# A change to a kernel

A Trainium2 kernel in raw Bass. Each change is traced through the code before it is run; then its result is given, and at the end why.

## The inputs

The reference program's inputs, by name, type and shape:

~~~text
x: float32 [2, 2048, 512]
cond_1024: float32 [2, 512]
L0_cond_Wx: float32 [512, 512]
L0_cond_Wh: float32 [512, 512]
L0_cond_b: float32 [512]
L0_ffn_w1: float32 [2048, 512]
L0_ffn_b1: float32 [2048]
L0_ffn_w2: float32 [512, 2048]
L0_ffn_b2: float32 [512]
~~~

## The kernel

This version passes the check below. Parts that the changes do not touch are left out, as marked.

~~~python
from contextlib import ExitStack
import concourse.bass as bass
from concourse import mybir
ALU = mybir.AluOpType
ACT = mybir.ActivationFunctionType
F32 = mybir.dt.float32
BF16 = mybir.dt.bfloat16
F16 = mybir.dt.float16
U16 = mybir.dt.uint16
I16 = mybir.dt.int16
I32 = mybir.dt.int32
AX_X = mybir.AxisListType.X
AX_XY = mybir.AxisListType.XY
P = 128
BATCH, T, D, F = 2, 2048, 512, 2048
KT = D // P
FT = F // P
COLS = P
CHUNKS = COLS // BATCH
STEPS = T // CHUNKS
SEAM = COLS - BATCH
GUESS = 20
FIXED = 12
assert FIXED % 4 == 0 and STEPS % 2 == 0
F16_BOUND = 60000.0
LEFT_OUT = 2.0 ** -11
WH_SCALE = 256.0
SEAM_TOL = 2.0 ** -17
GTOK = 512
NTOK = BATCH * T
GROUPS = NTOK // GTOK
SLOTS_PER_GROUP = GTOK // COLS
FIRST_GROUP = (STEPS - GUESS) // SLOTS_PER_GROUP
assert FIRST_GROUP * SLOTS_PER_GROUP == STEPS - GUESS == FIXED
X_ORDER = tuple((i + FIRST_GROUP) % GROUPS for i in range(GROUPS))
KEPT, SPILL = 4, 3
LAST = 4
HELD = (8, 9, 10, 11)
PLACE = {0: 0, 1: 1, 2: 2, 3: 3, 5: 0, 6: 1, 7: 2}
SPILLED = (5, 6, 7)
TURNS = (5, 6, 7, 3, 0, 1, 2, LAST)
def tokens(g):
    return (g + FIRST_GROUP) % GROUPS
STORED_AT = {5: 0, 6: 3, 7: 0, 3: 3, 0: 0, 1: 1, 2: 2}
Q_SLOT = (0, 1, 2, 3, 6, 5, 4, 7)
AHEAD = 2
assert GROUPS == KEPT + SPILL + 1
QUARTERS = 4
PAIRS = FT // 2
ACC_RING = 4
LATE = 12
EPS = 1e-8
ROUND = 1.5 * 2.0 ** 23
ACT_MAX = 255.0
W_MIN, W_MAX = -128.0, 127.0
LOWEST = -1.0e30
BITS_UNIT = 2.0 ** -24
HQ_RING = 8
OWN = (3, 7, 11, 15)
Y_RING = KT
TOGETHER = 3
IDLE_START = 7
IDLE_STATES = (3, 1, 1)
IDLE_HIDDEN = 9
IDLE_BANK = 7
STAT_LINKS = 6
def rnn_ffn_program(nc, xT, h0T, wx, wh, bT, w1, b1T, w2, b2T, ident, yT):
    with ExitStack() as ctx:
        def sb(name, shape, dt):
            return ctx.enter_context(nc.sbuf_tensor(name, shape, dt))
        def sem(name):
            return ctx.enter_context(nc.semaphore(name))
        arena_words = (STEPS * KT * COLS + (1 + STEPS) * D + FT * GTOK
                       + HQ_RING * GTOK // 2 + GTOK)
        arena = sb("arena", [P, arena_words], F32)
        def part(at, words, dtype=F32):
            area = arena[:, at:at + words]
            return area if dtype == F32 else area.bitcast(dtype)
        xw_words = STEPS * KT * COLS
        xw_area = part(0, xw_words)
        xw = xw_area.rearrange("p (s k c) -> p s k c", s=STEPS, k=KT)
        q_words = GROUPS * KT * GTOK // 2
        q_ints = part(0, q_words, U16).rearrange("p (g k t) -> p g k t", g=GROUPS, k=KT)
        q = part(0, q_words, F16).rearrange("p (g k t) -> p g k t", g=GROUPS, k=KT)
        states_flat = part(xw_words, (1 + STEPS) * D)
        states = states_flat.rearrange("p (s k c) -> p s k c", k=KT, c=COLS)
        x_in = states_flat[:, D:D + KT * NTOK].rearrange("p (g k t) -> p g k t", g=GROUPS, k=KT)
        work = xw_words + (1 + STEPS) * D
        fixed_words = FIXED * KT * COLS
        fixed_flat = part(work, fixed_words)
        fixed = fixed_flat.rearrange("p (s k c) -> p s k c", k=KT, c=COLS)
        wx_sb = part(work, 2048).rearrange("p (k n) -> p k n", k=KT)
        w_in = part(work + 2048, 4096).rearrange("p (a n) -> p a n", a=2)
        assert fixed_words == 2048 + 4096
        after_fixed = work + fixed_words
        wh_sb = part(after_fixed, 2048).rearrange("p (k n) -> p k n", k=KT)
        wh_high = part(after_fixed + 2048, 1024, F16).rearrange("p (k n) -> p k n", k=KT)
        guess = part(after_fixed + 3072, 512, F16).rearrange("p (a k c) -> p a k c", a=2, k=KT)
        error = guess
        idle_in = part(after_fixed + 3584, GTOK // 2, BF16)
        seam_diff = part(after_fixed + 3584, 512).rearrange("p (k c) -> p k c", k=KT)
        keep_words = FT * GTOK
        keep_at = xw_words + D - keep_words
        assert keep_at + KEPT * keep_words == work + keep_words
        keep_flat = part(keep_at, KEPT * keep_words)
        keep = keep_flat.rearrange("p (g f t) -> p g f t", g=KEPT, f=FT)
        rings = work + keep_words
        hidden = part(rings, HQ_RING * GTOK // 2, U16).rearrange("p (r t) -> p r t", r=HQ_RING)
        hq = part(rings, HQ_RING * GTOK // 2, F16).rearrange("p (r t) -> p r t", r=HQ_RING)
        q_first_ints = part(rings, KT * GTOK // 2, U16).rearrange("p (k t) -> p k t", k=KT)
        q_first = part(rings, KT * GTOK // 2, F16).rearrange("p (k t) -> p k t", k=KT)
        u_own = part(rings + HQ_RING * GTOK // 2, GTOK, I16).rearrange(
            "p (r t) -> p r t", r=2)
        last_tiles = FT - len(HELD)
        last_keep = part(0, last_tiles * GTOK).rearrange("p (f t) -> p f t", f=last_tiles)
        xb = part(last_tiles * GTOK, KT * GTOK).rearrange("p (k t) -> p k t", k=KT)
        y_scaled = part((last_tiles + KT) * GTOK, GTOK)
        assert (last_tiles + KT + 1) * GTOK <= keep_at
        assert Q_SLOT[LAST] * KT * GTOK // 2 >= last_tiles * GTOK
        w1t = sb("w1t", [P, KT, F], F16)
        w2t = sb("w2t", [P, FT, D], F16)
        w1_ints = w2t
        x_done = x_in[:, X_ORDER[0]:X_ORDER[0] + 2]
        assert X_ORDER[1] == X_ORDER[0] + 1
        w2_ints = x_done.bitcast(F16).rearrange("p g k t -> p (g k t)").rearrange(
            "p (i f) -> p i f", i=KT)
        def last_at(f):
            return f if f < HELD[0] else f - len(HELD)
        def last_source(f):
            return bank[:, f % 8, :] if f in HELD else last_keep[:, last_at(f), :]
        spill = nc.dram_tensor("spill", (SPILL, P, keep_words), F32, kind="Internal").ap()
        id32 = sb("id32", [P, P], F32)
        ones = sb("ones", [1, P], F32)
        b_sb = sb("b_sb", [P, KT], F32)
        b1_sb = sb("b1_sb", [P, FT], F32)
        b2_sb = sb("b2_sb", [P, KT], F32)
        w1_absmax = sb("w1_absmax", [P, FT], F32)
        w1_scale = sb("w1_scale", [P, FT], F32)
        w1_inv = sb("w1_inv", [P, FT], F32)
        w2_absmax = sb("w2_absmax", [P, KT], F32)
        w2_scale = sb("w2_scale", [P, KT], F32)
        w2_inv = sb("w2_inv", [P, KT], F32)
        slot_max = sb("slot_max", [P, 2 + STEPS], F32)
        seam_max = sb("seam_max", [P, 4], F32)
        wh_max = sb("wh_max", [P, 1], F32)
        error_max = sb("error_max", [P, 1], F32)
        stat = sb("stat", [P, 1], F32)
        stat_row = sb("stat_row", [1, 1], F32)
        seam_over = sb("seam_over", [P, 4], F32)
        ones_col = sb("ones_col", [P, 1], F32)
        redo_flag = sb("redo_flag", [1, 1], I32)
        s_in = sb("s_in", [P, 1], F32)
        s_in_inv = sb("s_in_inv", [P, 1], F32)
        s_hid = sb("s_hid", [P, 1], F32)
        s_hid_inv = sb("s_hid_inv", [P, 1], F32)
        acc_max = sb("acc_max", [P, GROUPS, FT], F32)
        acc_top = sb("acc_top", [P, FT], F32)
        s1 = sb("s1", [P, FT], F32)
        s1_inv = sb("s1_inv", [P, FT], F32)
        s1_bits = sb("s1_bits", [P, FT], F32)
        late_max = sb("late_max", [P, FT - LATE], F32)
        hid_parts = sb("hid_parts", [P, 1 + FT - LATE], F32)
        bq1 = sb("bq1", [P, FT], F32)
        t1 = sb("t1", [P, FT], F32)
        scale1 = sb("scale1", [P, FT], F32)
        bias1 = sb("bias1", [P, FT], F32)
        s2 = sb("s2", [P, KT], F32)
        s2_inv = sb("s2_inv", [P, KT], F32)
        s2_bits = sb("s2_bits", [P, KT], F32)
        bq2 = sb("bq2", [P, KT], F32)
        t2 = sb("t2", [P, KT], F32)
        bank = ctx.enter_context(nc.psum_tensor("bank", [P, 8, 512], F32))
        wx_in = [sem(f"wx_in{k}") for k in range(KT)]
        x0_in = [sem(f"x0_in{k}") for k in range(KT)]
        wh_in = sem("wh_in")
        h0_in = sem("h0_in")
        small_in = sem("small_in")
        b12_in = sem("b12_in")
        x_landed = [sem(f"x_landed{i}") for i in range(2)]
        w_landed = [sem(f"w_landed{i}") for i in range(2)]
        w_in_free = sem("w_in_free")
        idle_set = sem("idle_set")
        ones_set = sem("ones_set")
        wh_link = sem("wh_link")
        wh_split = sem("wh_split")
        w_link = sem("w_link")
        w_int_ready = sem("w_int_ready")
        w1_turned = sem("w1_turned")
        w2_turned = sem("w2_turned")
        xw_acc = sem("xw_acc")
        xw_free = sem("xw_free")
        bits_set = sem("bits_set")
        guess_laid = sem("guess_laid")
        guess_z = sem("guess_z")
        guess_ready = sem("guess_ready")
        z_ready = sem("z_ready")
        sum_ready = sem("sum_ready")
        state_ready = sem("state_ready")
        fixed_laid = sem("fixed_laid")
        fixed_z = sem("fixed_z")
        fixed_ready = sem("fixed_ready")
        error_ready = sem("error_ready")
        error_link = sem("error_link")
        fixed_copied = sem("fixed_copied")
        seams_moved = sem("seams_moved")
        stat_link = sem("stat_link")
        stat_ready = sem("stat_ready")
        stat_turned = sem("stat_turned")
        row_ready = sem("row_ready")
        stat_spread = sem("stat_spread")
        seams_judged = sem("seams_judged")
        seams_counted = sem("seams_counted")
        q_again = sem("q_again")
        flag_ready = sem("flag_ready")
        flag_seen = sem("flag_seen")
        repair_begun = sem("repair_begun")
        sc_link = sem("sc_link")
        q_ready = sem("q_ready")
        acc_ready = sem("acc_ready")
        half_ready = sem("half_ready")
        acc_seen = sem("acc_seen")
        acc_kept = sem("acc_kept")
        kept_seen = sem("kept_seen")
        spilled = [sem(f"spilled{n}") for n in range(QUARTERS)]
        fetched = [sem(f"fetched{n}") for n in range(QUARTERS)]
        hid_ready = sem("hid_ready")
        hid_turned = sem("hid_turned")
        hid_row = sem("hid_row")
# ... lines 229 to 247 left out
        def load_flag(engine):
            return engine.value_load(redo_flag[:, :], min_val=0, max_val=P)
        def while_seams_differ(engine, flag, repair, then=lambda: None):
            with engine.If(flag != 0):
                with engine.Fori(1, CHUNKS) as r:
                    again = load_flag(engine)
                    with engine.If(again != 0):
                        repair(r)
                then()
# ... lines 257 to 264 left out
            def load_x(i, par, first=False):
                if not first:
                    sp.wait_ge(x_landed[par], (i - 2) * 8 if par == 0 else (i - 1) * 8)
                nc.sync.dma_start(x_in[:, X_ORDER[i]], xT_v[X_ORDER[i]]).then_inc(x_landed[par], 16)
            def load_w(g, par, piece):
                sp.wait_ge(w_in_free, g + 1)
                nc.sync.dma_start(*piece).then_inc(w_landed[par], 16)
            def w1_piece(i, par):
                return w_in[:, par, :].rearrange("p (a d) -> p a d", a=4), w1_v[i]
# ... lines 274 to 303 left out
            def fetch(s, quarters):
                sp.wait_ge(relu_ready, (s + 1) * (FT - len(OWN)))
                sp.wait_ge(own_rounded, (s + 1) * len(OWN))
                for n in quarters:
                    sp.wait_ge(spilled[n], 16 * SPILL)
                    if s > 0:
                        sp.wait_ge(fetched[n], 16 * s)
                    at = PLACE[SPILLED[s]] * keep_words + n * piece
                    nc.sync.dma_start(keep_flat[:, at:at + piece],
                                      spill[s, :, n * piece:(n + 1) * piece]).then_inc(fetched[n], 16)
            def store(g):
                for d in range(KT):
                    sp.wait_ge(y_ready, Y_RING + g * KT + d + 1)
                    nc.sync.dma_start(yT_v[tokens(g), d], xb[:, d]).then_inc(y_stored[d], 16)
            def load_again(g):
                for d in range(KT):
                    sp.wait_ge(y_stored[d], g * 16)
                    nc.sync.dma_start(xb[:, d], xTk_v[tokens(g), d]).then_inc(xb_landed[d], 16)
# ... lines 322 to 348 left out
        def _(pe):
# ... lines 350 to 354 left out
            def idle_products(n, at, weights, source):
                for _ in range(n):
                    nc.tensor.matmul(bank[:, at, :], weights, source, start=True, stop=True)
            pe.wait_ge(idle_set, 1)
            idle_products(IDLE_START, 7, idle_in[:, 0:P], idle_in)
            def x_product(i, j, k):
                return nc.tensor.matmul(bank[:, j, :], wx_sb[:, k, j * P:(j + 1) * P],
                                        x_in[:, X_ORDER[i], k, :], start=(k == 0),
                                        stop=(k == KT - 1))
            def guess_bank(s, j):
                return bank[:, 4 + 2 * (s % 2) + j // 2, (j % 2) * COLS:(j % 2) * COLS + SEAM]
            def guess_step(s):
                n = s - (STEPS - GUESS)
                pe.wait_ge(guess_laid, n)
                for j in range(KT):
                    for k in range(KT):
                        if j == 0 and k % 2 == 0:
                            pe.wait_ge(guess_ready, 2 * (n - 1) + k // 2 + 1)
                        mm = nc.tensor.matmul(guess_bank(s, j), wh_high[:, k, j * P:(j + 1) * P],
                                              guess[:, (n - 1) % 2, k, 0:SEAM], start=False,
                                              stop=(k == KT - 1), skip_group_check=True)
                    if j % 2 == 1:
                        mm.then_inc(guess_z, 1)
# ... lines 378 to 391 left out
            def main_pass(first):
                with pe.Fori(0, STEPS // 2) as half:
                    s = half * 2
                    for par in range(2):
                        if par == 1:
                            pe.wait_ge(xw_free, KT + GROUPS * KT)
                        products(first + s + par, 4 - 4 * par, lambda k: states[:, s + par, k, :])
            def fix_step(t):
                at, par = 4 * (t % 2), (t - 1) % 2
                def add(j, k):
                    return nc.tensor.matmul(bank[:, at + j, BATCH:COLS],
                                            wh_high[:, k, j * P:(j + 1) * P],
                                            error[:, par, k, 0:SEAM], start=False,
                                            stop=(k == KT - 1), skip_group_check=True)
# ... lines 406 to 442 left out
            def spread_stat(n, meanwhile=lambda: None):
                pe.wait_ge(stat_ready, n + 1)
                nc.tensor.transpose(bank[0:1, 0, 0:P], stat[:, :], id32[:, :]).then_inc(stat_turned, 1)
                meanwhile()
                pe.wait_ge(row_ready, n + 1)
                nc.tensor.matmul(bank[:, 1, 0:1], ones[:, :], stat_row[:, :], start=True,
                                 stop=True).then_inc(stat_spread, 1)
            def count_seams(n, width):
                pe.wait_ge(seams_judged, n + 1)
                nc.tensor.matmul(bank[0:1, 2, 0:width], ones_col[:, :], seam_over[:, 0:width],
                                 start=True, stop=True).then_inc(seams_counted, 1)
# ... lines 454 to 462 left out
            def keep_going(n):
                idle_products(n, IDLE_BANK, w1t[:, 0, 0:P], w1t[:, 0, 0:GTOK])
# ... lines 465 to 468 left out
            count_seams(0, 4)
            pe.wait_ge(flag_ready, 1)
            def repair(r):
                pe.wait_ge(seams_moved, r)
                pe.sem_inc(repair_begun, 1)
                main_pass(r * STEPS)
                spread_stat(r)
                count_seams(r, 2)
                pe.wait_ge(flag_ready, r + 1)
                pe.sem_inc(flag_seen, 1)
            while_seams_differ(pe, load_flag(pe), repair,
# ... lines 480 to 513 left out
            def second_product(g, f, d):
                return nc.tensor.matmul(bank[:, 4 + d, :], w2t[:, f, d * P:(d + 1) * P],
                                        hq[:, f % HQ_RING, :], start=(f == 0), stop=(f == FT - 1))
            def wait_hidden(g, f):
                mine = sum(o < f for o in OWN)
                if f in OWN:
                    pe.wait_ge(own_ready, g * len(OWN) + mine + 1)
                else:
                    pe.wait_ge(relu_ready, g * (FT - len(OWN)) + f - mine + 1)
            def opening_products(g):
                for f in range(2):
                    wait_hidden(g, f)
                    for d in range(KT - 1):
                        if f == 0:
                            pe.wait_ge(y_ready, g * KT + d + 1)
                        second_product(g, f, d)
                pe.wait_ge(y_half, g + 1)
                for f in range(2):
                    second_product(g, f, KT - 1).then_inc(hq_used, 1)
            def last_products(g):
                for d in range(KT):
                    for f in range(FT - TOGETHER, FT):
                        if d == 0:
                            wait_hidden(g, f)
                        mm = second_product(g, f, d)
                        if d == KT - 1:
                            mm.then_inc(hq_used, 1)
                    if d < KT - 1:
                        mm.then_inc(y_acc, 1)
            def second_products(g):
                opening_products(g)
                for f in range(2, FT - TOGETHER):
                    wait_hidden(g, f)
                    for d in range(KT):
                        mm = second_product(g, f, d)
                    mm.then_inc(hq_used, 1)
                last_products(g)
# ... lines 551 to 553 left out
        def _(act):
# ... lines 555 to 558 left out
            def evacuate_tile(i, j):
                act.wait_ge(xw_acc, i * KT + j + 1)
                dst = xw_area.rearrange("p (g s k c) -> p g s k c", g=GROUPS, k=KT, c=COLS)
                nc.scalar.activation(dst[:, X_ORDER[i], :, j, :],
                                     bank[:, j, :].rearrange("p (s c) -> p s c", c=COLS),
                                     ACT.Identity, bias=b_sb[:, j:j + 1]).then_inc(xw_free, 1)
            def guess_pair(s, a):
                at = 4 + 2 * (s % 2) + a
                return bank[:, at, 0:2 * COLS].rearrange("p (k c) -> p k c", k=2)[:, :, 0:SEAM]
            def lay_guess(s):
                n = s - (STEPS - GUESS)
                if n > 2:
                    act.wait_ge(guess_ready, 2 * (n - 2) + 2)
                at = 4 + 2 * (s % 2)
                laid = bank[:, at:at + 2, 0:2 * COLS].rearrange("p a (k c) -> p a k c", k=2)
                src = xw[:, s].rearrange("p (a k) c -> p a k c", a=2)
                nc.scalar.activation(laid[:, :, :, 0:SEAM], src[:, :, :, 0:SEAM], ACT.Identity,
                                     scale=WH_SCALE).then_inc(guess_laid, 1)
            def guess_tanh(s):
                n = s - (STEPS - GUESS)
                for a in range(2):
                    act.wait_ge(guess_z, 2 * (n - 1) + a + 1)
                    if s < STEPS - 1:
                        nc.scalar.activation(guess[:, n % 2, 2 * a:2 * a + 2, 0:SEAM],
                                             guess_pair(s, a), ACT.Tanh,
                                             scale=1.0 / WH_SCALE).then_inc(guess_ready, 1)
                        continue
                    for j in range(2 * a, 2 * a + 2):
                        nc.scalar.activation(states[:, 0, j, BATCH:COLS], guess_pair(s, a)[:, j % 2],
                                             ACT.Tanh, scale=1.0 / WH_SCALE).then_inc(state_ready, 1)
# ... lines 589 to 608 left out
            def exact_tanh(n, src, dst):
                for j in range(KT):
                    act.wait_ge(sum_ready, n * KT + j + 1)
                    nc.scalar.activation(dst(j), src(j), ACT.Tanh).then_inc(state_ready, 1)
            def early_steps(first):
                with act.Fori(0, FIXED // 2) as half:
                    s = half * 2
                    for par in range(2):
                        exact_tanh(first + s + par, lambda j: fixed[:, s + par, j, :],
                                   lambda j: states[:, s + par + 1, j, :])
            def late_step(first, s, par):
                exact_tanh(first + s, lambda j: bank[:, 4 - 4 * par + j, 0:COLS],
                           lambda j: states[:, s + 1, j, :])
            def lay_fixed(t):
                at = 4 * (t % 2)
                if t > 2:
                    act.wait_ge(fixed_ready, 2 * (t - 2))
                else:
                    act.wait_ge(state_ready, (STEPS - 2 + t) * KT + KT)
                nc.scalar.activation(bank[:, at:at + KT, 0:COLS], fixed[:, t - 1], ACT.Identity,
                                     scale=WH_SCALE).then_inc(fixed_laid, 1)
            def fix_tanh(t):
                at = 4 * (t % 2)
                for a in range(2):
                    act.wait_ge(fixed_z, 2 * (t - 1) + a + 1)
                    nc.scalar.activation(fixed[:, t - 1, 2 * a:2 * a + 2, :],
                                         bank[:, at + 2 * a:at + 2 * a + 2, 0:COLS], ACT.Tanh,
                                         scale=1.0 / WH_SCALE).then_inc(fixed_ready, 1)
# ... lines 637 to 644 left out
            for t in range(1, FIXED + 1):
                fix_tanh(t)
                if t + 2 <= FIXED:
                    lay_fixed(t + 2)
            act.wait_ge(flag_ready, 1)
            def repair(r):
                early_steps(r * STEPS)
                with act.Fori(FIXED // 2, STEPS // 2) as half:
                    for par in range(2):
                        late_step(r * STEPS, half * 2 + par, par)
                act.wait_ge(flag_ready, r + 1)
                act.sem_inc(flag_seen, 1)
            while_seams_differ(act, load_flag(act), repair)
# ... lines 658 to 674 left out
                f = 2 * pair
                if f not in HELD:
                    act.wait_ge(acc_ready, (GROUPS - 1) * PAIRS + pair + 1)
                    if f > HELD[-1]:
                        act.wait_ge(acc_seen, pair - HELD[0] // 2 + 1)
                    nc.scalar.copy(last_keep[:, last_at(f):last_at(f) + 2, :],
                                   bank[:, f % 8:f % 8 + 2, :]).then_inc(acc_kept, 1)
            act.wait_ge(scales1_ready, 1)
            def relu(g, f, src):
                act.wait_ge(hq_used, g * FT + f + 1)
                nc.scalar.activation(hidden[:, f % HQ_RING, :], src, ACT.Relu,
                                     bias=bias1[:, f:f + 1],
                                     scale=scale1[:, f:f + 1]).then_inc(relu_ready, 1)
            def scale_output(g):
                d = KT - 1
                act.wait_ge(hq_used, HQ_RING + g * FT + FT)
                act.wait_ge(y_ready, Y_RING + g * KT)
                nc.scalar.mul(y_scaled[:, :], bank[:, 4 + d, :],
                              s2_bits[:, d:d + 1]).then_inc(y_half, 1)
            def relus(g, source, fetches=None, first=False):
                for f in range(FT):
                    if f == 4 and not first:
                        scale_output(g - 1)
                    if fetches is not None and f % (FT // QUARTERS) == 0:
                        act.wait_ge(fetched[f * QUARTERS // FT], fetches * 16)
                    if f not in OWN:
                        relu(g, f, source(f))
            relus(0, lambda f: keep[:, 0, f, :], first=True)
            act.wait_ge(scales2_ready, 1)
            with act.Fori(1, LAST) as g:
                relus(g, lambda f: keep[:, g, f, :])
            relus(LAST, last_source)
            with act.Fori(SPILLED[0], GROUPS) as g:
                relus(g, lambda f: keep[:, g - SPILLED[0], f, :], fetches=g - (SPILLED[0] - 1))
        @block.vector
        def _(dve):
            def linked(ins, link, value):
                ins.then_inc(link, 1)
                dve.wait_ge(link, value)
            nc.vector.memset(idle_in, 0.0).then_inc(idle_set, 1)
            dve.sem_inc(w_in_free, 2)
            W_LINKS = 6
            def integers(g, par, scales, inverses, absmax, first, n, ints):
                dve.wait_ge(w_landed[par], g * 8 + (16 - 8 * par))
                src = w_in[:, par, :].rearrange("p (a d) -> p a d", a=n)
                cols = bass.ds(first, n)
                linked(nc.vector.tensor_reduce(absmax[:, cols], src, AX_X, ALU.max,
                                               apply_absolute_value=True), w_link, g * W_LINKS + 1)
                linked(nc.vector.tensor_scalar(scales[:, cols], absmax[:, cols], EPS, 1.0 / W_MAX,
                                               ALU.max, ALU.mult), w_link, g * W_LINKS + 2)
                linked(nc.vector.reciprocal(inverses[:, cols], scales[:, cols]), w_link,
                       g * W_LINKS + 3)
                for a in range(n):
                    last = nc.vector.tensor_scalar(src[:, a, :], src[:, a, :],
                                                   inverses[:, bass.ds(first + a, 1)], ROUND,
                                                   ALU.mult, ALU.add)
                linked(last, w_link, g * W_LINKS + 4)
                flat = w_in[:, par, :]
                linked(nc.vector.tensor_scalar(flat, flat, ROUND + W_MIN, ROUND + W_MAX,
                                               ALU.max, ALU.min), w_link, g * W_LINKS + 5)
                linked(nc.vector.tensor_scalar(ints, flat, ROUND, None, ALU.subtract), w_link,
                       g * W_LINKS + 6)
                dve.sem_inc(w_int_ready, 1)
                dve.sem_inc(w_in_free, 1)
            with dve.Fori(0, 2) as half:
                i = half * 2
                for par in range(2):
                    first = (i + par) * 4
                    integers(i + par, par, w1_scale, w1_inv, w1_absmax, first, 4,
                             w1_ints[:, bass.ds(first, 4), :].rearrange("p a d -> p (a d)"))
            dve.wait_ge(wh_in, 16)
            linked(nc.vector.tensor_scalar(wh_high[:, :, :], wh_sb[:, :, :], WH_SCALE, F16_BOUND,
                                           ALU.mult, ALU.min), wh_link, 1)
            nc.vector.tensor_scalar(wh_high[:, :, :], wh_high[:, :, :], -F16_BOUND, None,
                                    ALU.max).then_inc(wh_split, 1)
            linked(nc.vector.tensor_reduce(wh_max[:, :], wh_sb[:, :, :], AX_XY, ALU.max,
                                           apply_absolute_value=True), wh_link, 2)
            nc.vector.tensor_scalar(seam_max[:, 0:1], wh_max[:, :], F16_BOUND / WH_SCALE, None,
                                    ALU.is_gt)
            dve.wait_ge(xw_acc, 2 * KT)
            with dve.Fori(2, 4) as half:
                i = half * 2
                for par in range(2):
                    tile = i + par - 4
                    integers(i + par, par, w2_scale, w2_inv, w2_absmax, tile, 1,
                             w2_ints[:, bass.ds(tile, 1), :].rearrange("p a f -> p (a f)"))
            def add_early(n, at, s):
                for j in range(KT):
                    dve.wait_ge(z_ready, n * KT + j + 1)
                    nc.vector.tensor_tensor(fixed[:, s, j, :], bank[:, at + j, 0:COLS], xw[:, s, j, :],
                                            ALU.add).then_inc(sum_ready, 1)
            def add_late(n, at, s):
                for j in range(KT):
                    z = bank[:, at + j, 0:COLS]
                    dve.wait_ge(z_ready, n * KT + j + 1)
                    nc.vector.tensor_tensor(z, z, xw[:, s, j, :], ALU.add).then_inc(sum_ready, 1)
            def largest_of(n, s):
                dve.wait_ge(state_ready, n * KT + KT)
                nc.vector.tensor_reduce(slot_max[:, bass.ds(s, 1)], states[:, s, :, :], AX_XY, ALU.max)
            def early_steps(first, largest):
                with dve.Fori(0, FIXED // 2) as half:
                    s = half * 2
                    for par in range(2):
                        add_early(first + s + par, 4 - 4 * par, s + par)
                        if largest:
                            largest_of(first + s + par, s + par)
            def late_steps(first):
                with dve.Fori(FIXED // 2, STEPS // 2) as half:
                    s = half * 2
                    for par in range(2):
                        add_late(first + s + par, 4 - 4 * par, s + par)
                        largest_of(first + s + par, s + par)
            def first_errors():
                for a in range(2):
                    dve.wait_ge(state_ready, STEPS * KT + 2 * a + 2)
                    nc.vector.tensor_tensor(error[:, 0, 2 * a:2 * a + 2, 0:SEAM],
                                            states[:, STEPS, 2 * a:2 * a + 2, 0:SEAM],
                                            states[:, 0, 2 * a:2 * a + 2, BATCH:COLS],
                                            ALU.subtract).then_inc(error_ready, 1)
                dve.wait_ge(error_ready, 2)
                linked(nc.vector.tensor_reduce(error_max[:, :], error[:, 0, :, 0:SEAM], AX_XY, ALU.max,
                                               apply_absolute_value=True), error_link, 1)
                nc.vector.tensor_scalar(seam_max[:, 1:2], error_max[:, :], LEFT_OUT, None, ALU.mult)
            def fix_pair(t, a):
                dve.wait_ge(fixed_ready, 2 * (t - 1) + a + 1)
                nc.vector.tensor_tensor(error[:, t % 2, 2 * a:2 * a + 2, 0:SEAM],
                                        fixed[:, t - 1, 2 * a:2 * a + 2, BATCH:COLS],
                                        states[:, t, 2 * a:2 * a + 2, BATCH:COLS],
                                        ALU.subtract).then_inc(error_ready, 1)
            def fixes():
                first_errors()
                for t in range(1, FIXED):
                    for a in range(2):
                        fix_pair(t, a)
                    nc.vector.tensor_reduce(slot_max[:, t:t + 1], fixed[:, t - 1, :, :], AX_XY, ALU.max)
                    if t == 1:
                        nc.vector.tensor_reduce(slot_max[:, STEPS:STEPS + 1], states[:, STEPS, :, :],
                                                AX_XY, ALU.max)
                for a in range(2):
                    if a == 0:
                        fix_pair(FIXED, a)
                    else:
                        dve.wait_ge(fixed_ready, 2 * FIXED)
                    slot = (FIXED, STEPS + 1)[a]
                    nc.vector.tensor_reduce(slot_max[:, slot:slot + 1],
                                            fixed[:, FIXED - 1, 2 * a:2 * a + 2, :], AX_XY,
                                            ALU.max).then_inc(error_link, 1)
                    if a == 0:
                        last_seam(a)
            def last_seam(a):
                dve.wait_ge(error_ready, 2 * FIXED + a + 1)
                nc.vector.tensor_reduce(seam_max[:, 2 + a:3 + a],
                                        error[:, FIXED % 2, 2 * a:2 * a + 2, 0:SEAM], AX_XY, ALU.max,
                                        apply_absolute_value=True).then_inc(error_link, 1)
            dve.wait_ge(xw_free, KT + GROUPS * KT)
            early_steps(0, False)
            late_steps(0)
            fixes()
            def largest_state():
                nc.vector.tensor_reduce(stat[:, :], slot_max[:, 1:STEPS + 2], AX_X,
                                        ALU.max).then_inc(stat_ready, 1)
            def judge_seams(width):
                nc.vector.tensor_scalar(seam_over[:, 0:width], seam_max[:, 0:width], SEAM_TOL, None,
                                        ALU.is_gt).then_inc(seams_judged, 1)
            def largest_row(n):
                dve.wait_ge(stat_turned, n + 1)
                nc.vector.tensor_reduce(stat_row[:, :], bank[0:1, 0, 0:P], AX_X,
                                        ALU.max).then_inc(row_ready, 1)
            def state_scale(n):
                dve.wait_ge(stat_spread, n + 1)
                linked(nc.vector.tensor_scalar(s_in[:, :], bank[:, 1, 0:1], EPS, 1.0 / ACT_MAX,
                                               ALU.max, ALU.mult), stat_link, n * STAT_LINKS + 1)
                linked(nc.vector.reciprocal(s_in_inv[:, :], s_in[:, :]), stat_link,
                       n * STAT_LINKS + 2)
            def raise_flag(n, width):
                dve.wait_ge(seams_counted, n + 1)
                nc.vector.tensor_reduce(redo_flag[:, :], bank[0:1, 2, 0:width], AX_X,
                                        ALU.max).then_inc(flag_ready, 1)
            def check_seams(r):
                base = r * STAT_LINKS - 4
                done = (r + 1) * (STEPS * KT) + KT
                def largest(lo, hi, i):
                    nc.vector.tensor_reduce(slot_max[:, STEPS + i:STEPS + i + 1],
                                            states[:, STEPS, lo:hi, :], AX_XY, ALU.max)
                    linked(nc.vector.tensor_tensor(seam_diff[:, lo:hi, 0:SEAM],
                                                   states[:, STEPS, lo:hi, 0:SEAM],
                                                   states[:, 0, lo:hi, BATCH:COLS], ALU.subtract),
                           stat_link, base + 2 * i + 1)
                    linked(nc.vector.tensor_reduce(seam_max[:, i:i + 1], seam_diff[:, lo:hi, 0:SEAM],
                                                   AX_XY, ALU.max, apply_absolute_value=True),
                           stat_link, base + 2 * i + 2)
                dve.wait_ge(state_ready, done - 1)
                largest(0, KT - 1, 0)
                dve.wait_ge(state_ready, done)
                largest(KT - 1, KT, 1)
                largest_state()
                judge_seams(2)
                largest_row(r)
                state_scale(r)
                raise_flag(r, 2)
            def group_states(g):
                at = tokens(g) * (KT * GTOK)
                if tokens(g) < FIRST_GROUP:
                    group = fixed_flat[:, at:at + KT * GTOK]
                else:
                    group = states_flat[:, at + D:at + D + KT * GTOK]
                return group.rearrange("p (s k c) -> p k s c", k=KT, c=COLS)
            def quantise_first(ready):
                for k in range(KT):
                    nc.vector.tensor_scalar(
                        q_first_ints[:, k, :].rearrange("p (s c) -> p s c", c=COLS),
                        group_states(TURNS[0])[:, k], s_in_inv[:, :], 0.0, ALU.mult,
                        ALU.max).then_inc(ready, 1)
            dve.wait_ge(error_link, 4)
            largest_state()
            fix_pair(FIXED, 1)
            largest_row(0)
            last_seam(1)
            dve.wait_ge(error_link, 5)
            judge_seams(4)
            state_scale(0)
            raise_flag(0, 4)
            quantise_first(q_ready)
            dve.wait_ge(flag_ready, 1)
            def repair(r):
                nc.vector.tensor_copy(states[:, 0, :, BATCH:COLS],
                                      states[:, STEPS, :, 0:SEAM]).then_inc(seams_moved, 1)
                dve.wait_ge(seams_moved, r)
                dve.sem_inc(repair_begun, 1)
                early_steps(r * STEPS, True)
                late_steps(r * STEPS)
                nc.vector.tensor_copy(fixed[:, :, :, :], states[:, 1:FIXED + 1, :, :]).then_inc(
                    fixed_copied, 1)
                dve.wait_ge(fixed_copied, r)
                check_seams(r)
                dve.sem_inc(flag_seen, 1)
            while_seams_differ(dve, load_flag(dve), repair, lambda: quantise_first(q_again))
            count = [0]
            def chain(ins):
                count[0] += 1
                linked(ins, sc_link, count[0])
            def bias_steps(b, s_inv, t):
                chain(nc.vector.tensor_tensor(t[:, :], b[:, :], s_inv[:, :], ALU.mult))
                chain(nc.vector.tensor_scalar(t[:, :], t[:, :], ROUND, None, ALU.add))
                chain(nc.vector.tensor_scalar(t[:, :], t[:, :], ROUND, None, ALU.subtract))
            def quantised_bias(bq, b, s, t):
                chain(nc.vector.tensor_tensor(t[:, :], t[:, :], s[:, :], ALU.mult))
                chain(nc.vector.tensor_tensor(t[:, :], t[:, :], b[:, :], ALU.subtract))
                chain(nc.vector.tensor_tensor(bq[:, :], b[:, :], t[:, :], ALU.add))
            def early_scales():
                chain(nc.vector.tensor_scalar(s1[:, :], w1_scale[:, :], s_in[:, :], None, ALU.mult))
                chain(nc.vector.reciprocal(s1_inv[:, :], s1[:, :]))
                chain(nc.vector.tensor_scalar(s1_bits[:, :], s1[:, :], 1.0 / BITS_UNIT, None,
                                              ALU.mult))
                bias_steps(b1_sb, s1_inv, t1)
                quantised_bias(bq1, b1_sb, s1, t1)
            def quantise(turn):
                states_of = group_states(TURNS[turn])
                for k in range(KT):
                    out = q_ints[:, Q_SLOT[TURNS[turn]], k, :].rearrange("p (s c) -> p s c", c=COLS)
                    last = nc.vector.tensor_scalar(out, states_of[:, k], s_in_inv[:, :], 0.0,
                                                   ALU.mult, ALU.max)
                last.then_inc(q_ready, 1)
            nc.vector.memset(acc_max[:, LAST, LATE:FT], LOWEST)
            for turn in range(1, AHEAD):
                quantise(turn)
            for turn, g in enumerate(TURNS):
                if turn + AHEAD < GROUPS:
                    quantise(turn + AHEAD)
                for pair in range(LATE // 2 if g == LAST else PAIRS):
                    f = 2 * pair
                    if g == LAST and f >= HELD[0]:
                        dve.wait_ge(acc_ready, turn * PAIRS + pair + 1)
                        source, seen = bank[:, f % 8:f % 8 + 2, :], acc_seen
                    else:
                        dve.wait_ge(acc_kept, ACC_RING + turn * PAIRS + pair + 1)
                        if g == LAST:
                            source = last_keep[:, last_at(f):last_at(f) + 2, :]
                        else:
                            source = keep[:, STORED_AT[g], f:f + 2, :]
                        seen = kept_seen
                    nc.vector.tensor_reduce(acc_max[:, g, f:f + 2], source, AX_X,
                                            ALU.max).then_inc(seen, 1)
                if turn == GROUPS - AHEAD:
                    dve.wait_ge(b12_in, 32)
                    early_scales()
            dve.wait_ge(kept_seen, GROUPS * PAIRS - (PAIRS - HELD[0] // 2))
            dve.wait_ge(acc_seen, (LATE - HELD[0]) // 2)
            chain(nc.vector.tensor_reduce(acc_top[:, :],
                                          acc_max[:, :, :].rearrange("p g f -> p f g"), AX_X,
                                          ALU.max))
            chain(nc.vector.tensor_tensor(acc_top[:, :], acc_top[:, :], s1_bits[:, :], ALU.mult))
            chain(nc.vector.tensor_tensor(acc_top[:, :], acc_top[:, :], bq1[:, :], ALU.add))
            nc.vector.tensor_reduce(hid_parts[:, 0:1], acc_top[:, :], AX_X, ALU.max)
            for f, width in ((LATE, 2), (LATE + 2, 1), (LATE + 3, 1)):
                if f == FT - 2:
                    dve.wait_ge(half_ready, 1)
                else:
                    dve.wait_ge(acc_ready, (GROUPS - 1) * PAIRS + f // 2 + 1)
                last = nc.vector.tensor_reduce(late_max[:, f - LATE:f - LATE + width],
                                               bank[:, f % 8:f % 8 + width, :], AX_X, ALU.max)
                if f != FT - 2:
                    last.then_inc(acc_seen, 1)
            dve.wait_ge(acc_seen, PAIRS - HELD[0] // 2)
            chain(nc.vector.tensor_tensor(late_max[:, :], late_max[:, :], s1_bits[:, LATE:FT],
                                          ALU.mult))
            chain(nc.vector.tensor_tensor(hid_parts[:, 1:1 + FT - LATE], late_max[:, :],
                                          bq1[:, LATE:FT], ALU.add))
            nc.vector.tensor_reduce(s_hid[:, :], hid_parts[:, :], AX_X, ALU.max).then_inc(hid_ready, 1)
            dve.wait_ge(hid_turned, 1)
            nc.vector.tensor_reduce(stat_row[:, 0:1], bank[0:1, 4, 0:P], AX_X,
                                    ALU.max).then_inc(hid_row, 1)
            dve.wait_ge(hid_spread, 1)
            chain(nc.vector.tensor_scalar(s_hid[:, :], bank[:, 4, P:P + 1], EPS, 1.0 / ACT_MAX, ALU.max,
                                          ALU.mult))
            chain(nc.vector.reciprocal(s_hid_inv[:, :], s_hid[:, :]))
            nc.vector.tensor_scalar(scale1[:, :], s1_bits[:, :], s_hid_inv[:, :], None, ALU.mult)
            nc.vector.tensor_scalar(bias1[:, :], bq1[:, :], s_hid_inv[:, :], None,
                                    ALU.mult).then_inc(scales1_ready, 1)
            def output(g, tiles, last=False):
                for d in tiles:
                    dve.wait_ge(xb_ready, g * KT + d + 1)
                    if d == KT - 1 and not last:
                        dve.wait_ge(y_half, 1 + g + 1)
                        nc.vector.tensor_tensor(xb[:, d], y_scaled[:, :], xb[:, d],
                                                ALU.add).then_inc(y_ready, 1)
                        continue
                    if d < KT - 1:
                        dve.wait_ge(y_acc, g * (KT - 1) + d + 1)
                    else:
                        dve.wait_ge(hq_used, HQ_RING + g * FT + FT)
                    nc.vector.scalar_tensor_tensor(
                        out=xb[:, d], in0=bank[:, 4 + d, :], scalar=s2_bits[:, d:d + 1],
                        in1=xb[:, d], op0=ALU.mult, op1=ALU.add).then_inc(y_ready, 1)
            def hidden_integers(g, f, source, first=False):
                mine = sum(o < f for o in OWN)
                r = u_own[:, mine % 2, :]
                if not (first and mine < 2):
                    dve.wait_ge(own_ready, g * len(OWN) + mine - 1)
                nc.vector.tensor_scalar(r, source(f), scale1[:, f:f + 1], bias1[:, f:f + 1],
                                        ALU.mult, ALU.add).then_inc(own_rounded, 1)
                dve.wait_ge(own_rounded, g * len(OWN) + mine + 1)
                dve.wait_ge(hq_used, g * FT + f + 1)
                nc.vector.tensor_scalar(hidden[:, f % HQ_RING, :], r, 0.0, ACT_MAX, ALU.max,
                                        ALU.min).then_inc(own_ready, 1)
            def hidden_group(g, source, fetches=None):
                for f in range(FT):
                    if f == 1:
                        output(g - 1, range(KT - 1))
                    if f == 3:
                        output(g - 1, range(KT - 1, KT))
                    if fetches is not None and f in OWN:
                        dve.wait_ge(fetched[f * QUARTERS // FT], fetches * 16)
                    if f in OWN:
                        hidden_integers(g, f, source)
            chain(nc.vector.tensor_scalar(s2[:, :], w2_scale[:, :], s_hid[:, :], None, ALU.mult))
            chain(nc.vector.reciprocal(s2_inv[:, :], s2[:, :]))
            chain(nc.vector.tensor_scalar(s2_bits[:, :], s2[:, :], 1.0 / BITS_UNIT, None, ALU.mult))
            bias_steps(b2_sb, s2_inv, t2)
            for f in range(FT):
                if f == 5:
                    quantised_bias(bq2, b2_sb, s2, t2)
                    dve.sem_inc(scales2_ready, 1)
                if f in OWN:
                    hidden_integers(0, f, lambda f: keep[:, 0, f, :], first=True)
            with dve.Fori(1, LAST) as g:
                hidden_group(g, lambda f: keep[:, g, f, :])
            hidden_group(LAST, last_source)
            with dve.Fori(SPILLED[0], GROUPS) as g:
                hidden_group(g, lambda f: keep[:, g - SPILLED[0], f, :],
                             fetches=g - (SPILLED[0] - 1))
            output(GROUPS - 1, range(KT), last=True)
def kernel(**inputs):
    import numpy as np
    import concourse.bacc as bacc
    from concourse.bass_utils import run_bass_kernel_spmd
    def steps_first(a):
        a = np.asarray(a).reshape(BATCH, CHUNKS, STEPS, D)
        return np.ascontiguousarray(a.transpose(3, 2, 1, 0).reshape(D, NTOK))
    def by_partition(a, tiles):
        return np.ascontiguousarray(np.asarray(a).reshape(tiles, P).T)
    h0 = np.asarray(inputs["cond_1024"]).T.reshape(KT, P, BATCH).transpose(1, 0, 2)
    arrays = {
        "x_t": steps_first(inputs["x"]),
        "h0_t": np.ascontiguousarray(h0),
        "wx": np.ascontiguousarray(inputs["L0_cond_Wx"]),
        "wh": np.ascontiguousarray(inputs["L0_cond_Wh"]),
        "b_t": by_partition(inputs["L0_cond_b"], KT),
        "w1": np.ascontiguousarray(inputs["L0_ffn_w1"]),
        "b1_t": by_partition(inputs["L0_ffn_b1"], FT),
        "w2": np.ascontiguousarray(inputs["L0_ffn_w2"]),
        "b2_t": by_partition(inputs["L0_ffn_b2"], KT),
        "identity": np.eye(P, dtype=np.float32),
    }
    nc = bacc.Bacc("TRN2", target_bir_lowering=False, num_devices=1)
    args = [nc.dram_tensor(name, a.shape, mybir.dt.from_np(a.dtype), kind="ExternalInput").ap()
            for name, a in arrays.items()]
    y_t = nc.dram_tensor("y_t", (D, NTOK), F32, kind="ExternalOutput").ap()
    rnn_ffn_program(nc, *args, y_t)
    result = run_bass_kernel_spmd(nc, [arrays], core_ids=[0])
    y = result.results[0]["y_t"].reshape(D, STEPS, CHUNKS, BATCH).transpose(3, 2, 1, 0)
    return np.ascontiguousarray(y.reshape(BATCH, T, D))
~~~

## The check

Each version is built for the chip and then run in the instruction-level simulator with its race detector on. The run must end, and the outputs must be finite and agree with the reference within bounds. A version can fail by a data race, a semaphore race, a deadlock, NaN or inf, wrong values, a read of memory that it has not written, or a refusal by the build. The simulator fills memory that was never written with NaN and refuses most reads of bytes that still belong to an earlier tile. The race detector takes semaphore waits and drains, with what follows from them, as order. Queue order serves between TensorE's matmuls and transposes, except in the row-tile case below; on another engine it does not order a compute instruction's write after an earlier compute instruction's read, whatever the distance. It also counts as data races, when nothing orders them, two engines on one PSUM bank and 32-partition quadrant, reads included; two matmuls from different row tiles of one tiling mode into one bank and quadrant; and two Pool instructions in which different Q7 cores both read or both write the same 16 partitions, the cores being counted from each operand's start partition. A wait on an engine's compute instruction covers its earlier compute instructions. Most reads of SBUF or PSUM bytes last written under another tensor's name are refused, padding included.

## Change 1, to the kernel above

~~~diff
--- before.py
+++ after.py
@@ -25,7 +25,7 @@
 F16_BOUND = 60000.0
 LEFT_OUT = 2.0 ** -11
 WH_SCALE = 256.0
-SEAM_TOL = 2.0 ** -17
+SEAM_TOL = 2.0 ** -20
 GTOK = 512
 NTOK = BATCH * T
 GROUPS = NTOK // GTOK
~~~

### Trace

1. The diff has one hunk. `SEAM_TOL` goes from 2^-17 (7.63e-6) to 2^-20 (9.54e-7). Its only printed use is the immediate in `judge_seams`: `nc.vector.tensor_scalar(seam_over[:, 0:width], seam_max[:, 0:width], SEAM_TOL, None, ALU.is_gt)`. No shape, buffer, bank, semaphore count or index uses it.

2. Operand legality. The Trainium skill's VectorE page gives an fp32 immediate as a scalar operand, and 2^-20 is exact in fp32. `seam_max` columns 0 to 3 are still written by the `wh_max` comparison, `first_errors` and `last_seam` for a = 0 and 1. `dve.wait_ge(error_link, 5)` stands before `judge_seams(4)`. This closes.

3. What does the value decide? `seam_over` goes through `count_seams(0, 4)` to bank 2, `raise_flag(0, 4)` writes `redo_flag`, and `while_seams_differ` branches on it.
   - Column 0 holds 0 or 1, so its verdict is unchanged.
   - Column 1 is `error_max * LEFT_OUT`; the limit on `error_max` falls from 2^-6 to 2^-9 (1.95e-3).
   - Columns 2 and 3 hold the largest change at step 12; their limit falls to 9.54e-7.

4. Does the flag now rise? The guess uses fp16 weights and states, each rounded by up to about 2^-12 relative, so a first error under 2^-9 is plausible. An assumed 7e-4 shrinking by 0.5 a step for 12 steps is 1.7e-7, below the limit; at 0.6 it is 1.5e-6, above it. The inputs are not printed, so both branches have to be followed.

5. Flag zero: no repair, and the same instructions run as in the passing version. Values are identical.

6. Flag nonzero, r = 1. DVE copies `states[:, STEPS, :, 0:SEAM]` into slot 0 and waits `seams_moved` ≥ 1. That wait also covers the earlier `quantise_first(q_ready)` reads of `fixed` before `add_early` overwrites it. PE waits `seams_moved`, then runs `main_pass(32)`. `q_first` lies at `work + 8192`, which is `after_fixed + 2048`: the `wh_high` words. `wh_high` appears in the guess and fix code; the body of `products` is left out, so its weight operand is not asserted here.

7. Counts in the repair. `state_ready` stands at 4 + 128 = 132 after the first pass. For r = 1, `done` = 2*128 + 4 = 260, which is 132 plus 128 new tanh increments. At r = 2 it is 388, and at r = 63 it is 8196. `largest_of(32, 0)` waits 132 and `largest_of(63, 31)` waits 256. All can be met.

8. `stat_link`: `state_scale(0)` uses 1 and 2. At r = 1 base is 2, `largest` uses 3 to 6, and `state_scale(1)` uses 7 and 8. At r = 2 base is 8, giving 9 to 14. Six per turn agrees with `STAT_LINKS`. `stat_ready`, `row_ready`, `stat_spread` and `seams_counted` each gain one per turn against `n + 1`.

9. Can ACT or PE read an old flag? Both carry `wait_ge(flag_ready, r + 1)` before the next `load_flag`. Can DVE overwrite the flag before those loads? Its write in turn r depends on PE's `seams_counted` and ACT's `state_ready` of that turn, both issued after their loads. This closes for those engines.

10. DVE itself: `raise_flag(r, 2)` ends `check_seams`, then `dve.sem_inc(flag_seen, 1)`, then the loop's `load_flag`. No printed `wait_ge(flag_ready, r + 1)` stands between on DVE, unlike `dve.wait_ge(flag_ready, 1)` before the first load. The skill warns that a same-engine read-after-write is not made safe by the pipeline flush. Whether `sem_inc` or `value_load` drains is not shown. This stays an open risk, and only on the repair branch.

11. Does the repair end, with good values? Turn 1 restarts each chunk from a state 32 steps past its guess, so the new seam difference should be near fp32 noise (about 1e-7), below 9.54e-7. At worst `Fori(1, CHUNKS)` stops at 63. Afterwards `fixed` is refreshed from `states[:, 1:FIXED + 1]`, waited by `fixed_copied` ≥ r, and `quantise_first(q_again)` rewrites `q_first`. PE's matching `then` lines are left out. Results would be at least as exact as before.

12. Weighing. A stricter threshold cannot make values worse; it can only send the run into the repair. The riskiest access is DVE's reload of `redo_flag`, reached only if the flag rises; on the path without repair, `dve.wait_ge(flag_ready, 1)` closes the load. Repair counts agree over the first, second and last turns. The forecast is a pass, with a data race on `redo_flag` as the main alternative.

Verdict before the run: it passes the check (chance of passing: 73 in 100).

### Result

The version failed with a data race.

~~~text
RaceCondition: Single-core race (core 0)
READ(redo_flag) without proper synchronization with prior op WRITE(redo_flag) which is DVE instruction #441, but this READ is only synchronized with DVE instructions through #440.
Prior Instruction I-4469 : DVE TensorReduce wait:S[seams_counted]>=R[DVE_tmp_4427] out=[dt.int32@redo_flag_set:[[1, 1], [1, 1]]] in=[dt.float32@bank_set+1024:[[4096, 1], [1, 2]]] op=AluOpType.max axis=AxisListType.X  update:S[flag_ready]++1
Current Instruction I-4114 : DVE TensorLoad out=[R[DVE_tmp_load_redo_flag_4113]] in=[dt.int32@redo_flag_set:[[1, 1], [1, 1]]] 
~~~

## Trying a fix

Step 10 found this fault. DVE's write #441 is `raise_flag(r, 2)`, I-4469; the loop's `load_flag`, I-4114, is ordered only through #440. `dve.wait_ge(flag_ready, r + 1)` at the repair's end supplies the missing order.

~~~diff
--- before.py
+++ after.py
@@ -908,4 +908,5 @@
                 dve.wait_ge(fixed_copied, r)
                 check_seams(r)
+                dve.wait_ge(flag_ready, r + 1)
                 dve.sem_inc(flag_seen, 1)
             while_seams_differ(dve, load_flag(dve), repair, lambda: quantise_first(q_again))
~~~

`flag_ready` is 1 after the first flag and r + 1 after turn r, so the new wait is met by the write just issued and orders it before the next load. It adds no increment and cannot deadlock. PE and ACT already wait for the same count. The remaining risk is a second fault on the repair path, in later turns or in the left-out lines that follow `q_again`. Chance of passing: 85 in 100.

The patched version passed the check.

The run confirms that the added wait closes the reported race and that no second fault appeared on this input's path; the patched version was not run on a chip. It does not show how many repair turns ran. The wait cures the fault and keeps the stricter `SEAM_TOL`. It gives up only DVE's running on past its unfinished flag write. The end of `check_seams`, after `raise_flag(r, 2)`, would serve too.

## Why change 1 failed

The deciding rule is the check's: between DVE instructions such as these, only semaphore waits and drains, with what follows from them, count as order for the reload.

In the passing kernel the same lines stood, protected because the looser tolerance left the flag zero and the `If` was skipped.

A chip is likely harmed: the Trainium skill's PSUM page says the sequencer waits only for dispatch of earlier instructions, not completion, so the load could take the old flag. The old flag is nonzero inside a turn that ran its repair, so where the new flag is zero DVE could run a turn that PE and ACT skip, and hang. Not run on a chip.

The trace in hindsight. Step 10 found the exact pair and the missing wait, then left it as "an open risk" because "Whether `sem_inc` or `value_load` drains is not shown". The check names what counts as order, and neither instruction is a wait or drain in the printed code; the explicit `dve.wait_ge(flag_ready, 1)` before the first load points the same way. That was enough to call the race certain on the repair branch.

Step 4 left the branch undecided with assumed shrink rates of 0.5 and 0.6. The inputs are not printed, so the branch could not be computed, but a 2^-20 limit, eight times tighter, on a difference left by fp16 steps gave no ground to favour the path without repair. Step 4's figure for fp16 rounding is also low by a factor of two: with 11 significant bits it is up to 2^-11 relative, the value of `LEFT_OUT`. Step 12 nevertheless forecast a pass. Step 9's closing for PE and ACT and the counts in steps 7 and 8 hold.

To carry over. When a change to a threshold can open a branch that the passing run skipped, check every flag reload inside it, on the writing engine too: a register load needs a semaphore wait that covers the write, on the writing instruction or a later compute instruction of its engine, or, for a load on the writing engine itself, a drain between the two, or what follows from such waits and drains.
